# Two-layer transformer: binary-weight attention, mixture of experts, coupling network, squared-score attention

A Trainium2 kernel in raw Bass, and a series of changes to it. Each change is traced through the code, then its result is given.

The program normalizes 8 batches of 512 rows and runs attention, an expert mixture, a coupling network and a second attention, with semaphores written by hand. In `attention1` the sync queue loads `xs`, the tensor engine projects it in `q_k` and `values`, the scalar engine copies each `q_k` projection to `full`, and the vector engine casts it to the first bf16 part. The GpSimd engine subtracts out two more parts in `split_one`, and the sync queue's `stack` copies the parts into `qs` and `ks`, adding `STACK` = 192 to `stack_a` or `stack_b` per batch. Scores are squared, masked and weighed, and `divide`, `finish_step` and `result` turn the sums into output rows. Many buffers alternate by `par`, work for batch i + 2 is interleaved with batch i, and inside the batch loops the order between engines rests on semaphore counts that grow by a fixed amount per batch.

## The inputs

The reference program's inputs, by name, type and shape:

~~~text
L0_attn_x: float32 [8, 512, 128]
L0_attn_Wq: float32 [128, 128]
L0_attn_bq: float32 [128]
L0_attn_Wk: float32 [128, 128]
L0_attn_bk: float32 [128]
L0_attn_Wv: float32 [128, 128]
L0_attn_bv: float32 [128]
L0_attn_Wp: float32 [128, 128]
L0_attn_bp: float32 [128]
L0_ffn_gate_w: float32 [128, 8]
L0_ffn_w_gate: float32 [8, 128, 256]
L0_ffn_w_up: float32 [8, 128, 256]
L0_ffn_w_down: float32 [8, 256, 128]
L0_ffn_ws_gate: float32 [128, 256]
L0_ffn_ws_up: float32 [128, 256]
L0_ffn_ws_down: float32 [256, 128]
L1_attn_Wq: float32 [256, 128]
L1_attn_Wk: float32 [256, 128]
L1_attn_Wv: float32 [128, 128]
L1_attn_Wo: float32 [128, 128]
L1_ffn_cn_w1: float32 [128, 128]
L1_ffn_cn_b1: float32 [128]
L1_ffn_cn_w2: float32 [128, 64]
L1_ffn_cn_b2: float32 [64]
L1_ffn_cn_w3: float32 [64, 32]
L1_ffn_cn_b3: float32 [32]
L1_ffn_cn_w4: float32 [32, 1]
L1_ffn_cn_b4: float32 [1]
L1_ffn_gc_w1: float32 [128, 64]
L1_ffn_gc_b1: float32 [64]
L1_ffn_gc_w2: float32 [64, 32]
L1_ffn_gc_b2: float32 [32]
L1_ffn_gc_w3: float32 [32, 1]
L1_ffn_gc_b3: float32 [1]
L1_ffn_adaptive_range: float32 [1]
~~~

## The kernel

This version passes the check below. Parts that the changes do not touch are left out, as marked.

~~~python
from contextlib import ExitStack
import numpy as np
import concourse.bass as bass
from concourse import mybir
F32 = mybir.dt.float32
BF16 = mybir.dt.bfloat16
U32 = mybir.dt.uint32
ALU = mybir.AluOpType
ACT = mybir.ActivationFunctionType
AX_X = mybir.AxisListType.X
P = 128
C = 128
B, T = 8, 512
TT = T // P
NT = B * TT
H, DH = 16, 8
DQ1 = 16
GH = 4
NG = H // GH
STRIP = P // GH
NCOMP = C + H
STEPS = NG * TT
PAIRS = ((0, 0), (0, 1), (1, 0), (1, 1), (0, 2), (2, 0))
KROWS = 96
EPS_LN = 1e-5
EXPERTS, DFF = 8, 256
CHUNKS = DFF // P
EPS_L1 = 1e-12
def wait(engine, semaphore, count):
    if isinstance(count, int) and count <= 0:
        return
    engine.wait_ge(semaphore, count)
# ... lines 33 to 52 left out
CONST_COLS = 3 * P + NG * NCOMP + P + EXPERTS * EXPERTS
def build_program(nc, io):
    with ExitStack() as whole:
        def keep(name, shape, dt=F32):
            return whole.enter_context(nc.sbuf_tensor(name, shape, dt))
        S = {}
        S["bank"] = [whole.enter_context(nc.psum_tensor(f"bank{i}", [P, T], F32)) for i in range(2)]
        S["quad"] = whole.enter_context(nc.psum_tensor("quad", [P, 4, T], F32))
        S["av"] = whole.enter_context(nc.psum_tensor("av", [P, T], F32))
        S["misc"] = whole.enter_context(nc.psum_tensor("misc", [P, T], F32))
# ... lines 63 to 86 left out
def prepare_weights(nc, io, S):
    names = ("Wq", "Wk", "Wv", "Wp")
    with ExitStack() as ctx:
        def sb(name, shape, dt=F32):
            return ctx.enter_context(nc.sbuf_tensor(name, shape, dt))
        def sem(name):
            return ctx.enter_context(nc.semaphore(name))
# ... lines 94 to 113 left out
        def _(sp):
            sp.dma_start(S["const"][:, :], io["shape_constants"]).then_inc(loaded, 16)
            for n, name in enumerate(names):
                if n >= 2:
                    sp.dma_start(w[:, n, :], io["L0_attn_" + name]).then_inc(loaded, 32)
                    continue
                for f in range(2):
                    rows = slice(64 * f, 64 * (f + 1))
                    sp.dma_start(w[rows, n, :], io["L0_attn_" + name][rows, :].rearrange("(h d) c -> d h c", d=DH))\
                      .then_inc(loaded, 16)
                    sp.dma_start(S["bqk"][rows, n:n + 1],
                                 io["L0_attn_bq" if n == 0 else "L0_attn_bk"][rows].rearrange("(h d o) -> d h o", d=DH, o=1),
                                 allow_slow_non_contiguous=True)\
                      .then_inc(small, 16)
            sp.dma_start(S["bv"][:, :], io["L0_attn_bv"].rearrange("(o c) -> o c", o=1).broadcast_to([P, C])).then_inc(small, 16)
            sp.dma_start(S["bp"][:, :], io["L0_attn_bp"].rearrange("(o c) -> o c", o=1).broadcast_to([P, C])).then_inc(small, 16)
            for n, name in enumerate(("Wq", "Wk")):
                for k in range(2):
                    src = io["L1_attn_" + name][k * P:(k + 1) * P, :].rearrange("(h d) c -> d h c", d=DQ1)
                    sp.dma_start(w1[:, 2 * n + k, :], src).then_inc(loaded1, 16)
            for n, name in enumerate(("Wv", "Wo")):
                sp.dma_start(w1[:, 4 + n, :], io["L1_attn_" + name]).then_inc(loaded1, 16)
            sp.wait_ge(small, 96)
        @block.scalar
        def _(act):
            act.wait_ge(loaded, 16 * 9)
            act.activation(sign[:, :, :], w[:, :, :], ACT.Sign).then_inc(signed, 1)
            act.wait_ge(turned, 1)
            act.activation(S["w1T"][:, 0:T], S["quad"][:, 0, :], ACT.Copy)
            act.activation(S["w1T"][:, T:], S["quad"][:, 1, 0:2 * P], ACT.Copy)
            act.wait_ge(turned, 2)
            act.activation(S["wT"][:, :], S["misc"][:, :], ACT.Copy).then_inc(copied, 1)
        @block.vector
        def _(dve):
            dve.wait_ge(loaded, 16 * 9)
            dve.tensor_reduce(alpha[:, 0:4], w[:, :, :], AX_X, ALU.add, apply_absolute_value=True).then_inc(summed, 1)
            dve.wait_ge(signed, 1)
            dve.tensor_tensor(diff[:, :, :], sign[:, :, :], w[:, :, :], ALU.subtract).then_inc(differed, 1)
            dve.wait_ge(summed, 1)
            dve.tensor_scalar(alpha[:, 4:8], alpha[:, 0:4], 1.0 / C, None, ALU.mult).then_inc(meaned, 1)
            dve.wait_ge(differed, 1)
            dve.tensor_tensor(binary[:, :, :], w[:, :, :], diff[:, :, :], ALU.add).then_inc(rebuilt, 1)
            dve.wait_ge(rebuilt, 1)
            dve.wait_ge(meaned, 1)
            dve.tensor_tensor(scaled[:, :, :], binary[:, :, :], alpha[:, 4:8, None].broadcast_to([P, 4, C]), ALU.mult).then_inc(multiplied, 1)
        @block.tensor
        def _(pe):
            pe.wait_ge(loaded, 16 * 9)
            pe.wait_ge(loaded1, 16 * 6)
            for n in range(6):
                last = pe.transpose(S["quad"][:, n // 4, (n % 4) * P:(n % 4 + 1) * P], w1[:, n, :], S["ident"])
            last.then_inc(turned, 1)
            pe.wait_ge(multiplied, 1)
            for n in range(4):
                last = pe.transpose(S["misc"][:, n * P:(n + 1) * P], scaled[:, n, :], S["ident"])
            last.then_inc(turned, 1)
def layer_norm(nc, io, S, tag, source):
    x, xnT = S["x"], S["xnT"]
    with ExitStack() as ctx:
        def sb(name, shape, dt=F32):
            return ctx.enter_context(nc.sbuf_tensor(f"{tag}_{name}", shape, dt))
        def sem(name):
            return ctx.enter_context(nc.semaphore(f"{tag}_{name}"))
# ... lines 177 to 197 left out
        def tiles(c):
            return slice(TT * c, TT * (c + 1))
        if source is not None:
            @block.sync
            def _(sp):
                xv = source.rearrange("b (t p) c -> b p t c", p=P)
                for c in range(B):
                    sp.dma_start(x[:, tiles(c), :], xv[c]).then_inc(loaded[c], 16)
# ... lines 206 to 230 left out
        def _(act):
            for c in range(B):
                act.wait_ge(centred, c + 1)
                if c >= 2:
                    act.wait_ge(spread, c - 1)
                act.activation(sq[:, c % 2], xc[:, tiles(c), :], ACT.Square).then_inc(squared, 1)
            act.wait_ge(shifted, 1)
            act.activation(std[:, :], vare[:, :], ACT.Sqrt).then_inc(rooted, 1)
            for c in range(B):
                act.wait_ge(turned, c + 1)
                act.activation(xnT[:, T * c:T * (c + 1)], S["bank"][c % 2][:, :], ACT.Copy).then_inc(stored, 1)
        @block.tensor
        def _(pe):
            for c in range(B):
                pe.wait_ge(scaled, c + 1)
                if c >= 2:
                    pe.wait_ge(stored, c - 1)
                for t in range(TT):
                    last = pe.transpose(S["bank"][c % 2][:, t * P:(t + 1) * P], xc[:, TT * c + t, :], S["ident"])
                last.then_inc(turned, 1)
def attention0(nc, io, S):
    scale = DH ** -0.5
    with ExitStack() as ctx:
        def sb(name, shape, dt=F32):
            return ctx.enter_context(nc.sbuf_tensor("a0_" + name, shape, dt))
        def sem(name):
            return ctx.enter_context(nc.semaphore("a0_" + name))
# ... lines 258 to 279 left out
        second = sem("second")
        split = sem("split")
        stack_a, stack_b = sem("stack_a"), sem("stack_b")
        v_read = sem("v_read")
        max_mm, max_red = sem("max_mm"), sem("max_red")
# ... lines 285 to 290 left out
        c_mm, rec, yn_done = sem("c_mm"), sem("rec"), sem("yn_done")
        yt_mm, yt_read = sem("yt_mm"), sem("yt_read")
        pr_mm, so_done, so_out = sem("pr_mm"), sem("so_done"), sem("so_out")
        bank, quad, av, misc = S["bank"], S["quad"], S["av"], S["misc"]
        wT = S["wT"]
        block = ctx.enter_context(nc.Block())
        STACK = 16 * 2 * len(PAIRS)
        @block.sync
        def _(sp):
            def known(value):
                return value if isinstance(value, int) else sp.snap(sp.to_reg(value))
            def load_xs(b, par, col):
                col = known(col)
                mine, used = known(16 * b), known(b - 1)
                wait(sp, xs_in, mine)
                wait(sp, v_mm, used)
                sp.dma_start(xs[par][:, :], S["xnT"][:, bass.ds(col, T)]).then_inc(xs_in, 16)
            def stack(b, par, half):
                done = stack_b if half else stack_a
                split_now, scores_now, before = known(2 * b + 2), known(64 * (b - 2) + 32 * (half + 1)), known(STACK * b)
                wait(sp, done, before)
                wait(sp, split, split_now)
                wait(sp, s_mm, scores_now)
                rows = slice(64 * half, 64 * half + 64)
                heads = slice(8 * half, 8 * half + 8)
                for n, (i, j) in enumerate(PAIRS):
                    for op, (dst, part) in enumerate(((qs, i), (ks, j))):
                        src = parts[op][rows, part, :]
                        sp.dma_start(dst[par][DH * n:DH * (n + 1), heads, :], src).then_inc(done, 16)
            def max_rows(b, par, half):
                split_now, before = known(2 * b + half + 1), known(48 * (2 * b + half))
                wait(sp, mrows, before)
                wait(sp, ns_done, split_now)
                for i in range(3):
                    sp.dma_start(qs[par][KROWS + i:KROWS + i + 1, 8 * half:8 * half + 8, :],
                                 nparts[:, i, :]).then_inc(mrows, 16)
            def store_s(b, tile0):
                tile0, summed, before = known(tile0), known(b + 1), known(16 * b)
                wait(sp, so_out, before)
                wait(sp, so_done, summed)
                sp.dma_start(S["s"][:, bass.ds(tile0, TT), :], so[:, :, :]).then_inc(so_out, 16)
            def main(i, par, n):
                max_rows(i, par, 1)
                if n <= 5:
                    load_xs(i + 2, par, (i + 2) * T)
                if n >= 1:
                    store_s(i - 1, (i - 1) * TT)
                if n <= 5:
                    stack(i + 2, par, 0)
                if n <= 6:
                    max_rows(i + 1, 1 - par, 0)
                if n <= 5:
                    stack(i + 2, par, 1)
            sp.wait_ge(cleared, 3)
            sp.wait_ge(onesset, 1)
            load_xs(0, 0, 0)
            load_xs(1, 1, T)
            for b in range(2):
                stack(b, b, 0)
                stack(b, b, 1)
            max_rows(0, 0, 0)
            main(0, 0, 0)
            main(1, 1, 1)
            with sp.Fori(1, 3) as j:
                main(j * 2, 0, 2)
                main(j * 2 + 1, 1, 3)
# ... lines 357 to 360 left out
        @block.gpsimd
        def _(pool):
            pool.memset(qs[0][:, :, :].bitcast(U32), 0).then_inc(cleared, 1)
            pool.memset(ks[0][:, :, :].bitcast(U32), 0).then_inc(cleared, 1)
            pool.memset(qs[1][:, :, :].bitcast(U32), 0).then_inc(cleared, 1)
            def split_one(b, op):
                f, r, pt = full[op], rest[op], parts[op]
                wait(pool, qk_read, 2 * b + op + 1)
                pool.tensor_tensor(r[:, :], f[:, :], pt[:, 0, :], ALU.subtract).then_inc(rested, 1)
                pool.tensor_tensor(pt[:, 1, :], f[:, :], pt[:, 0, :], ALU.subtract).then_inc(second, 1)
                wait(pool, rested, 2 * b + op + 1)
                wait(pool, second, 2 * b + op + 1)
                pool.tensor_tensor(pt[:, 2, :], r[:, :], pt[:, 1, :], ALU.subtract).then_inc(split, 1)
            for b in range(2):
                for op in range(2):
                    split_one(b, op)
            for i in range(2):
                for op in range(2):
                    split_one(i + 2, op)
            with pool.Fori(1, 3) as j:
                for n in range(2):
                    for op in range(2):
                        split_one(j * 2 + n + 2, op)
        @block.tensor
        def _(pe):
            def q_k(b, par, op):
                if op == 0:
                    wait(pe, xs_in, 16 * (b + 1))
                pe.matmul(misc[:, :], wT[:, op * C:(op + 1) * C], xs[par][:, :], start=True, stop=True)\
                  .then_inc(k_mm if op else q_mm, 1)
            def values(b, par):
                for t in range(TT):
                    last = pe.matmul(misc[:, t * P:(t + 1) * P], xs[par][:, t * P:(t + 1) * P], wT[:, 2 * C:3 * C],
                                     start=True, stop=True)
                last.then_inc(v_mm, 1)
            def max_tile(b, par, u):
                h, qt = u // TT, u % TT
                if u == 0:
                    wait(pe, stack_a, STACK * (b + 1))
                if u == 32:
                    wait(pe, stack_b, STACK * (b + 1))
                if u % 2 == 0:
                    wait(pe, max_red, 32 * b + u // 2 - 1)
# ... lines 404 to 440 left out
            def turn_y(b):
                wait(pe, yn_done, 2 * b + 2)
                for t in range(TT):
                    last = pe.transpose(misc[:, t * P:(t + 1) * P], yn[:, t, :], S["ident"])
                last.then_inc(yt_mm, 1)
            def project(b):
                wait(pe, yt_read, b + 1)
# ... lines 448 to 461 left out
            def main(i, par, n):
                for t in range(STEPS):
                    for j in range(GH):
                        score(i, par, t, j)
                        if n <= 6:
                            max_tile(i + 1, 1 - par, 4 * t + j)
                    if t >= 1:
                        weigh(i, par, t - 1)
                    elif n >= 1:
                        weigh(i - 1, 1 - par, STEPS - 1)
                    if t == 1:
                        wait(pe, so_done, i - 1)
                        wait(pe, ns_done, 2 * i + 1)
                        max_turn(i, 1)
                    if t == 2 and n <= 5:
                        wait(pe, ns_done, 2 * i + 2)
                        q_k(i + 2, par, 0)
                    if t == 3 and n <= 5:
                        wait(pe, qk_read, 2 * i + 5)
                        q_k(i + 2, par, 1)
                    if t == 4 and n <= 6:
                        wait(pe, qk_read, 2 * i + 6) if n <= 5 else wait(pe, ns_done, 2 * i + 2)
                        values(i + 1, 1 - par)
                    if 5 <= t <= 8 and n >= 1:
                        if t == 5:
                            wait(pe, v_read, i + 2) if n <= 6 else wait(pe, ns_done, 2 * i + 2)
                        finish_step(i - 1, 1 - par, t - 5, n)
                    if t == 9 and n <= 6:
                        wait(pe, so_done, i) if n >= 1 else wait(pe, v_read, i + 2)
                        max_turn(i + 1, 0)
            q_k(0, 0, 0)
# ... lines 493 to 511 left out
            weigh(7, 1, STEPS - 1)
            pe.wait_ge(so_done, 7)
            for k in range(4):
                finish_step(7, 1, k, 8)
        @block.scalar
        def _(act):
            def read_qk(b, op):
                wait(act, k_mm if op else q_mm, b + 1)
                wait(act, stack_b, STACK * b)
                wait(act, split, 2 * b - 1 + op)
                act.activation(full[op][:, :], misc[:, :], ACT.Identity, bias=S["bqk"][:, op:op + 1])
                act.activation(parts[op][:, 0, :], misc[:, :], ACT.Identity, bias=S["bqk"][:, op:op + 1])\
# ... lines 524 to 535 left out
            def read_yT(b):
                wait(act, yt_mm, b + 1)
                wait(act, pr_mm, b)
                act.activation(yT[:, :], misc[:, :], ACT.Copy).then_inc(yt_read, 1)
            def main(i, par, n):
                for t in range(STEPS):
                    exps(i, t)
                    if t == 0 and n >= 1:
                        read_o(i - 1, 1 - par, NG - 1)
                    if t > 0 and t % TT == 0:
                        read_o(i, par, t // TT - 1)
                    if t == 2 and n <= 5:
                        read_qk(i + 2, 0)
                    if t == 3 and n <= 5:
                        read_qk(i + 2, 1)
                    if t == 7 and n >= 1:
                        read_yT(i - 1)
# ... lines 553 to 565 left out
        def _(dve):
# ... lines 567 to 600 left out
            def divide(b, pair):
# ... lines 602 to 606 left out
                if pair == 0:
                    wait(dve, yt_mm, b)
                dve.tensor_tensor(yn[:, 2 * pair:2 * pair + 2, :].rearrange("p k (h d) -> p k h d", d=DH),
                                  m[:, :, 0:C].rearrange("p k (h d) -> p k h d", d=DH),
                                  rden[:, :, :, None].broadcast_to([P, 2, H, DH]), ALU.mult).then_inc(yn_done, 1)
            def read_s(b):
                wait(dve, pr_mm, b + 1)
                wait(dve, so_out, 16 * b)
                dve.tensor_tensor(so[:, :, :], misc[:, :].rearrange("p (t c) -> p t c", t=TT),
                                  S["bp"][:, None, :].broadcast_to([P, TT, C]), ALU.add).then_inc(so_done, 1)
            def main(i, par, n):
                for t in range(STEPS):
                    if n <= 6:
                        maxima(i + 1, 2 * t)
                        maxima(i + 1, 2 * t + 1)
                    if t == 1:
                        split_max(i, 1)
                    if t == 4 and n <= 6:
                        read_v(i + 1, 1 - par)
                    if t in (5, 6) and n >= 1:
                        divide(i - 1, t - 5)
                    if t == 8 and n >= 1:
                        read_s(i - 1)
                    if t == 9 and n <= 6:
                        split_max(i + 1, 0)
# ... lines 632 to 645 left out
def route(nc, io, S):
    E = EXPERTS
    with ExitStack() as ctx:
        def sb(name, shape, dt=F32):
            return ctx.enter_context(nc.sbuf_tensor("r_" + name, shape, dt))
        def sem(name):
            return ctx.enter_context(nc.semaphore("r_" + name))
# ... lines 653 to 671 left out
        def _(sp):
            sp.dma_start(gate[:, :], io["L0_ffn_gate_w"]).then_inc(loaded, 16)
        @block.tensor
        def _(pe):
            pe.wait_ge(loaded, 16)
            for t in range(NT):
                last = pe.matmul(S["misc"][:, E * t:E * (t + 1)], S["xnT"][:, P * t:P * (t + 1)], gate[:, :],
                                 start=True, stop=True)
            last.then_inc(scored, 1)
        @block.scalar
        def _(act):
            act.wait_ge(step, 2)
            act.activation(expo[:, :, :], shifted[:, :, :], ACT.Exp).then_inc(exponents, 1)
# ... lines 685 to 721 left out
def moe(nc, io, S):
    E = EXPERTS
    UNITS = CHUNKS * (E + 1)
    with ExitStack() as ctx:
        def sb(name, shape, dt=F32):
            return ctx.enter_context(nc.sbuf_tensor("m_" + name, shape, dt))
        def sem(name):
            return ctx.enter_context(nc.semaphore("m_" + name))
# ... lines 730 to 755 left out
        def _(sp):
            def known(value):
                return value if isinstance(value, int) else sp.snap(sp.to_reg(value))
# ... lines 759 to 772 left out
            def store(b, par):
                tile0, before, done = known(b * TT), known(16 * b), known(b + 1)
                wait(sp, x_out, before)
                wait(sp, x_done, done)
                sp.dma_start(S["x"][:, bass.ds(tile0, TT), :], xo[par][:, :, :]).then_inc(x_out, 16)
            load(0, 0)
# ... lines 779 to 836 left out
        def _(act):
            def sequence(b, par):
                for u in range(UNITS):
                    wait(act, g_mm, UNITS * b + u + 1)
                    wait(act, h_done, UNITS * b + u - 1)
                    act.activation(act_g[u % 2][:, :], gate_bank[u % 2][:, :], ACT.Silu).then_inc(silu_done, 1)
                wait(act, d_mm, UNITS * (b + 1))
                wait(act, prod_done, b)
                act.activation(gated[:, :, :], out_bank(par).rearrange("p (t c) -> p t c", t=TT), ACT.Silu).then_inc(out_silu, 1)
            sequence(0, 0)
            sequence(1, 1)
            with act.Fori(1, B // 2) as j:
                for par in range(2):
                    sequence(j * 2 + par, par)
        @block.vector
        def _(dve):
            def weigh(b, par, e):
                wait(dve, wb_mm, 8 * b + e + 1)
                wait(dve, u_mm, UNITS * b + 2 * e if e >= 2 else UNITS * b - 2 + 2 * e - 0)
                dve.tensor_tensor(xw[e % 2][:, :], wb_bank[:, :], xs[par][:, :], ALU.mult).then_inc(xw_done, 1)
            def finish(b, par):
                wait(dve, out_silu, b + 1)
                dve.tensor_tensor(prod[:, :, :], gated[:, :, :], st[par][:, :, :], ALU.mult).then_inc(prod_done, 1)
                wait(dve, prod_done, b + 1)
                wait(dve, x_out, 16 * (b - 1))
                dve.tensor_tensor(xo[par][:, :, :], prod[:, :, :], xt[par][:, :, :], ALU.add).then_inc(x_done, 1)
            def sequence(b, par):
                wait(dve, inputs_in, 64 * (b + 1))
# ... lines 865 to 877 left out
def coupling(nc, io, S):
    CYCLES = 3
    D2, D3 = C // 2, C // 4
    with ExitStack() as ctx:
        def sb(name, shape, dt=F32):
            return ctx.enter_context(nc.sbuf_tensor("c_" + name, shape, dt))
        def sem(name):
            return ctx.enter_context(nc.semaphore("c_" + name))
# ... lines 886 to 913 left out
        def _(sp):
            n = 0
            for dst, name, rows in ((w1, "cn_w1", C), (w2, "cn_w2", C), (w3, "cn_w3", D2), (w4, "cn_w4", D3),
                                    (v1, "gc_w1", C), (v2, "gc_w2", D2), (v3, "gc_w3", D3)):
                if rows < C:
                    sp.wait_ge(zeroed, 1)
                sp.dma_start(dst[0:rows, :], io["L1_ffn_" + name]).then_inc(loaded, 16)
            for k, name, rows in ((B1, "cn_b1", C), (B2, "cn_b2", D2), (B3, "cn_b3", D3), (G1, "gc_b1", D2), (G2, "gc_b2", D3)):
                sp.dma_start(bias[0:rows, k:k + 1], io["L1_ffn_" + name].rearrange("(c o) -> c o", o=1)).then_inc(loaded, 16)
            for k, name in ((B4, "cn_b4"), (G3, "gc_b3"), (AR, "adaptive_range")):
                sp.dma_start(bias[:, k:k + 1], io["L1_ffn_" + name].rearrange("(o c) -> o c", o=1).broadcast_to([P, 1]))\
                  .then_inc(loaded, 16)
        LOADED = 16 * 15
        @block.gpsimd
        def _(pool):
            for n, a in enumerate((w3, w4, v2, v3, bias, g1, g2)):
                last = pool.memset(a[:, :], 0.0)
            last.then_inc(zeroed, 1)
            pool.memset(h2[:, :], 0.0)
            pool.memset(h3[:, :], 0.0).then_inc(prepared, 1)
            for t in range(B):
                pool.tensor_copy(out[:, cols(t)], S["xnT"][:, cols(t)]).then_inc(copied, 1)
        def item(n):
            return n % B
# ... lines 938 to 986 left out
        def _(act):
# ... lines 988 to 1014 left out
            cycle(0, True)
            with act.Fori(1, CYCLES) as c:
                cycle(c, False)
            for k in range(3):
# ... lines 1019 to 1025 left out
        def _(dve):
# ... lines 1027 to 1050 left out
            for t in range(B):
                update(t, t)
            with dve.Fori(1, CYCLES) as c:
                for t in range(B):
                    update(c * B + t, t)
            for t in range(B):
                dve.wait_ge(turned, t + 1)
                dve.tensor_copy(S["s"][:, TT * t:TT * (t + 1), :], bank[t % 2][:, :].rearrange("p (m c) -> p m c", m=TT))\
                   .then_inc(stored, 1)
def attention1(nc, io, S):
    with ExitStack() as ctx:
        def sb(name, shape, dt=F32):
            return ctx.enter_context(nc.sbuf_tensor("a1_" + name, shape, dt))
        def sem(name):
            return ctx.enter_context(nc.semaphore("a1_" + name))
        xs = [sb(f"xs{i}", [C, T]) for i in range(2)]
        full = [sb(f"full{i}", [P, T]) for i in range(2)]
        rest = [sb(f"rest{i}", [P, T]) for i in range(2)]
        parts = [sb(f"parts{i}", [P, 3, T], BF16) for i in range(2)]
        qs = [sb(f"qs{i}", [KROWS, H, T], BF16) for i in range(2)]
        ks = [sb(f"ks{i}", [KROWS, H, T], BF16) for i in range(2)]
        va = [sb(f"va{i}", [P, TT, H, STRIP]) for i in range(2)]
        vext = [sb(f"vext{i}", [P, TT, NCOMP]) for i in range(2)]
        probs = sb("probs", [P, 8, T])
        osb = [sb(f"osb{i}", [P, NG, T]) for i in range(2)]
        den = sb("den", [P, 2, H])
        rden = sb("rden", [P, 2, H])
        yn = sb("yn", [P, TT, C])
        yT = sb("yT", [C, T])
        xg = sb("xg", [P, 2, TT, C])
        prod = sb("prod", [P, TT, C])
        so = sb("so", [P, TT, C])
        zeroed, filled = sem("zeroed"), sem("filled")
        xs_in, xg_in = sem("xs_in"), sem("xg_in")
        qk_mm, qk_read, qk_cast = sem("qk_mm"), sem("qk_read"), sem("qk_cast")
        rested, second, split = sem("rested"), sem("second"), sem("split")
        stack_a, stack_b = sem("stack_a"), sem("stack_b")
        v_mm, v_read = sem("v_mm"), sem("v_read")
        s_mm, squared, masked = sem("s_mm"), sem("squared"), sem("masked")
        av_mm, o_read = sem("av_mm"), sem("o_read")
        c_mm, floored, rec, yn_done = sem("c_mm"), sem("floored"), sem("rec"), sem("yn_done")
        yt_mm, yt_read = sem("yt_mm"), sem("yt_read")
        pr_mm, prod_done, so_done, so_out = sem("pr_mm"), sem("prod_done"), sem("so_done"), sem("so_out")
        quad, av, misc = S["quad"], S["av"], S["bank"][0]
        misc2 = S["bank"][1]
        block = ctx.enter_context(nc.Block())
        STACK = 16 * 2 * len(PAIRS)
        @block.sync
        def _(sp):
            def known(value):
                return value if isinstance(value, int) else sp.snap(sp.to_reg(value))
            def load_xs(b, par):
                col, mine, used, projected = known(b * T), known(16 * b), known(b - 1), known(4 * (b - 1))
                wait(sp, xs_in, mine)
                wait(sp, qk_mm, projected)
                wait(sp, v_mm, used)
                sp.dma_start(xs[par][:, :], S["xnT"][:, bass.ds(col, T)]).then_inc(xs_in, 16)
            def load_xg(b):
                tile0, mine, used = known(b * TT), known(32 * b), known(b)
                wait(sp, xg_in, mine)
                wait(sp, so_done, used)
                sp.dma_start(xg[:, 0], S["x"][:, bass.ds(tile0, TT), :]).then_inc(xg_in, 16)
                sp.dma_start(xg[:, 1], S["s"][:, bass.ds(tile0, TT), :]).then_inc(xg_in, 16)
            def stack(b, par, half):
                done = stack_b if half else stack_a
                split_now, scores_now, before = known(4 * b + 2 + 2 * half), known(64 * (b - 2) + 32 * (half + 1)), known(STACK * b)
                wait(sp, done, before)
                wait(sp, split, split_now)
                wait(sp, s_mm, scores_now)
                heads = slice(8 * half, 8 * half + 8)
                for n, (i, j) in enumerate(PAIRS):
                    for op, (dst, part) in enumerate(((qs, i), (ks, j))):
                        sp.dma_start(dst[par][DQ1 * n:DQ1 * (n + 1), heads, :], parts[op][:, part, :]).then_inc(done, 16)
            def store(b):
                row, summed, before = known(b), known(b + 1), known(16 * b)
                wait(sp, so_out, before)
                wait(sp, so_done, summed)
                sp.dma_start(io["out"].rearrange("b (t p) c -> p b t c", p=P)[:, bass.ds(row, 1), :, :],
                             so[:, :, :]).then_inc(so_out, 16)
            def main(i, par, n):
                if n <= 5:
                    load_xs(i + 2, par)
                if n >= 1:
                    store(i - 1)
                    load_xg(i)
                if n <= 5:
                    stack(i + 2, par, 0)
                    stack(i + 2, par, 1)
            load_xs(0, 0)
            load_xs(1, 1)
            load_xg(0)
            for b in range(2):
                stack(b, b, 0)
                stack(b, b, 1)
            main(0, 0, 0)
            main(1, 1, 1)
            with sp.Fori(1, B // 2 - 1) as j:
                main(j * 2, 0, 2)
                main(j * 2 + 1, 1, 3)
            main(B - 2, 0, 6)
            main(B - 1, 1, 7)
            store(B - 1)
            sp.wait_ge(so_out, 16 * B)
        @block.gpsimd
        def _(pool):
            def split_one(c, op):
                f, r, pt = full[op], rest[op], parts[op]
                wait(pool, qk_cast, c + 1)
                pool.tensor_tensor(r[:, :], f[:, :], pt[:, 0, :], ALU.subtract).then_inc(rested, 1)
                pool.tensor_tensor(pt[:, 1, :], f[:, :], pt[:, 0, :], ALU.subtract).then_inc(second, 1)
                wait(pool, rested, c + 1)
                wait(pool, second, c + 1)
                pool.tensor_tensor(pt[:, 2, :], r[:, :], pt[:, 1, :], ALU.subtract).then_inc(split, 1)
            for b in range(4):
                for k in range(4):
                    split_one(4 * b + k, k % 2)
            with pool.Fori(1, B // 2 - 1) as j:
                for n in range(2):
                    for k in range(4):
                        split_one(8 * j + (4 * (n + 2) + k), k % 2)
        @block.tensor
        def _(pe):
            def q_k(b, par, k):
                half, op = k // 2, k % 2
                if k == 0:
                    wait(pe, xs_in, 16 * (b + 1))
                w = S["wk1T"] if op else S["wq1T"]
                wait(pe, qk_read, 4 * b + k)
                pe.matmul(misc2[:, :], w[:, half * P:(half + 1) * P], xs[par][:, :], start=True, stop=True).then_inc(qk_mm, 1)
            def values(b, par):
                for t in range(TT):
                    last = pe.matmul(misc[:, t * P:(t + 1) * P], xs[par][:, t * P:(t + 1) * P], S["wv1T"],
                                     start=True, stop=True)
                last.then_inc(v_mm, 1)
            def score(b, par, t, j):
                g, kt = t // TT, t % TT
                h, n = GH * g + j, 4 * t + j
                if t == 0 and j == 0:
                    wait(pe, stack_a, STACK * (b + 1))
                if t == 8 and j == 0:
                    wait(pe, stack_b, STACK * (b + 1))
                wait(pe, squared, 64 * b + n - 3)
                pe.matmul(quad[:, n % 4, kt * P:T], ks[par][:, h, kt * P:(kt + 1) * P], qs[par][:, h, kt * P:T],
# ... lines 1194 to 1205 left out
            def gather(b, par, pair):
                if pair == 0:
                    wait(pe, o_read, 4 * b + 4)
                for k in range(2):
                    t = 2 * pair + k
                    for kt in range(t + 1):
                        pe.matmul(misc[:, k * NCOMP:(k + 1) * NCOMP], S["tri"] if kt == t else S["ones"], vext[par][:, kt, :],
                                  start=(kt == 0), stop=False)
                    for g in range(NG):
# ... lines 1215 to 1217 left out
            def finish_step(i, par, k):
# ... lines 1219 to 1223 left out
                elif k == 2:
                    wait(pe, yn_done, 2 * i + 2)
                    for t in range(TT):
                        last = pe.transpose(misc[:, t * P:(t + 1) * P], yn[:, t, :], S["ident"])
                    last.then_inc(yt_mm, 1)
                else:
                    wait(pe, yt_read, i + 1)
                    for t in range(TT):
                        last = pe.matmul(misc[:, t * P:(t + 1) * P], yT[:, t * P:(t + 1) * P], S["wo1T"],
                                         start=True, stop=True)
                    last.then_inc(pr_mm, 1)
            def main(i, par, n):
                for t in range(STEPS):
                    for j in range(GH):
                        score(i, par, t, j)
                    if t >= 1:
                        weigh(i, par, t - 1)
                    elif n >= 1:
                        weigh(i - 1, 1 - par, STEPS - 1)
                    if n <= 5 and t in (1, 2, 11, 12):
                        q_k(i + 2, par, t - 1 if t < 8 else t - 9)
                    if 3 <= t <= 6 and n >= 1:
                        if t == 3:
                            wait(pe, v_read, 2 * i + 2)
                        finish_step(i - 1, 1 - par, t - 3)
                    if t == 7 and n <= 6:
                        wait(pe, prod_done, i) if n >= 1 else wait(pe, v_read, 2 * i + 2)
                        values(i + 1, 1 - par)
            for b in range(2):
                for k in range(4):
                    q_k(b, b, k)
            values(0, 0)
            main(0, 0, 0)
            main(1, 1, 1)
            with pe.Fori(1, B // 2 - 1) as j:
                main(j * 2, 0, 2)
                main(j * 2 + 1, 1, 3)
            main(B - 2, 0, 6)
            main(B - 1, 1, 7)
            weigh(B - 1, 1, STEPS - 1)
            for k in range(4):
                if k == 0:
                    pe.wait_ge(prod_done, B - 1)
                finish_step(B - 1, 1, k)
        @block.scalar
        def _(act):
            def read_qk(b, k):
                half, op = k // 2, k % 2
                wait(act, qk_mm, 4 * b + k + 1)
                wait(act, split, 4 * b + k - 1)
                act.activation(full[op][:, :], misc2[:, :], ACT.Copy).then_inc(qk_read, 1)
            def squares(b, t):
                kt = t % TT
# ... lines 1277 to 1287 left out
            def read_yT(b):
                wait(act, yt_mm, b + 1)
                wait(act, pr_mm, b)
                act.activation(yT[:, :], misc[:, :], ACT.Copy).then_inc(yt_read, 1)
            def main(i, par, n):
                for t in range(STEPS):
                    squares(i, t)
                    if t == 0 and n >= 1:
                        read_o(i - 1, 1 - par, NG - 1)
                    if t > 0 and t % TT == 0:
                        read_o(i, par, t // TT - 1)
                    if n <= 5 and t in (1, 2, 11, 12):
                        read_qk(i + 2, t - 1 if t < 8 else t - 9)
                    if t == 5 and n >= 1:
                        read_yT(i - 1)
# ... lines 1303 to 1306 left out
            main(1, 1, 1)
            with act.Fori(1, B // 2 - 1) as j:
                main(j * 2, 0, 2)
                main(j * 2 + 1, 1, 3)
            main(B - 2, 0, 6)
            main(B - 1, 1, 7)
            read_o(B - 1, 1, NG - 1)
            read_yT(B - 1)
        @block.vector
        def _(dve):
            for i in range(2):
                dve.memset(va[i][:, :, :, :].bitcast(U32), 0).then_inc(zeroed, 1)
            for i in range(2):
                dve.memset(vext[i][:, :, C:NCOMP], 1.0)
            dve.wait_ge(zeroed, 2)
            for i in range(2):
                dve.memset(va[i][:, :, :, DH:DH + 1], 1.0).then_inc(filled, 1)
            dve.wait_ge(filled, 2)
            def cast(b, k):
                half, op = k // 2, k % 2
                wait(dve, qk_read, 4 * b + k + 1)
                if half == 0:
                    wait(dve, stack_b, STACK * b)
                else:
                    wait(dve, stack_a, STACK * (b + 1))
                dve.tensor_copy(parts[op][:, 0, :], full[op][:, :]).then_inc(qk_cast, 1)
            def mask(b, t):
                kt = t % TT
                for j in range(GH):
                    n = 4 * t + j
                    block_ = probs[:, n % 8, kt * P:(kt + 1) * P]
                    wait(dve, squared, 64 * b + n + 1)
                    dve.tensor_tensor(block_, block_, S["tri"], ALU.mult).then_inc(masked, 1)
            def read_v(b, par):
                wait(dve, v_mm, b + 1)
                wait(dve, av_mm, 16 * (b - 1))
                wait(dve, c_mm, 2 * (b - 1))
                dve.tensor_copy(va[par][:, :, :, 0:DH], misc[:, :].rearrange("p (t h d) -> p t h d", t=TT, d=DH)).then_inc(v_read, 1)
                dve.tensor_copy(vext[par][:, :, 0:C], misc[:, :].rearrange("p (t c) -> p t c", t=TT)).then_inc(v_read, 1)
            def divide(b, pair):
                c = 2 * b + pair + 1
                wait(dve, c_mm, c)
                m = misc[:, 0:2 * NCOMP].rearrange("p (k n) -> p k n", k=2)
                dve.tensor_scalar(den[:, :, :], m[:, :, C:NCOMP], 2 * EPS_L1, None, ALU.add).then_inc(floored, 1)
                wait(dve, floored, c)
                dve.reciprocal(rden[:, :, :], den[:, :, :]).then_inc(rec, 1)
                wait(dve, rec, c)
                if pair == 0:
                    wait(dve, yt_mm, b)
                dve.tensor_tensor(yn[:, 2 * pair:2 * pair + 2, :].rearrange("p k (h d) -> p k h d", d=DH),
                                  m[:, :, 0:C].rearrange("p k (h d) -> p k h d", d=DH),
                                  rden[:, :, :, None].broadcast_to([P, 2, H, DH]), ALU.mult).then_inc(yn_done, 1)
            def result(b):
                wait(dve, pr_mm, b + 1)
                wait(dve, xg_in, 32 * (b + 1))
                dve.tensor_tensor(prod[:, :, :], misc[:, :].rearrange("p (t c) -> p t c", t=TT), xg[:, 1], ALU.mult).then_inc(prod_done, 1)
                wait(dve, prod_done, b + 1)
                wait(dve, so_out, 16 * b)
                dve.tensor_tensor(so[:, :, :], prod[:, :, :], xg[:, 0], ALU.add).then_inc(so_done, 1)
            def main(i, par, n):
                for t in range(STEPS):
                    mask(i, t)
                    if n <= 5 and t in (1, 2, 11, 12):
                        cast(i + 2, t - 1 if t < 8 else t - 9)
                    if t in (3, 4) and n >= 1:
                        divide(i - 1, t - 3)
                    if t == 6 and n >= 1:
                        result(i - 1)
                    if t == 7 and n <= 6:
                        read_v(i + 1, 1 - par)
# ... lines 1377 to 1381 left out
            main(1, 1, 1)
            with dve.Fori(1, B // 2 - 1) as j:
                main(j * 2, 0, 2)
                main(j * 2 + 1, 1, 3)
# ... lines 1386 to 1390 left out
_INS = ["L0_attn_x", "L0_attn_Wq", "L0_attn_bq", "L0_attn_Wk", "L0_attn_bk", "L0_attn_Wv", "L0_attn_bv", "L0_attn_Wp",
# ... lines 1392 to 1396 left out
def kernel(**inputs):
    import concourse.bacc as bacc
    from concourse.bass_utils import run_bass_kernel_spmd
    nc = bacc.Bacc("TRN2", target_bir_lowering=False, num_devices=1)
# ... lines 1401 to 1403 left out
    for name, a in arrays.items():
        io[name[3:]] = nc.dram_tensor(name, a.shape, mybir.dt.from_np(a.dtype), kind="ExternalInput").ap()
    io["out"] = nc.dram_tensor("out_0", (B, T, C), F32, kind="ExternalOutput").ap()
# ... lines 1407 to 1410 left out
~~~

## The check

Each version is built for the chip and then run in the instruction-level simulator with its race detector on. The run must end, and the outputs must be finite and agree with the reference within bounds. A version can fail by a data race (a PSUM bank conflict among them), a semaphore race, a deadlock, NaN or inf, wrong values, a read of memory that it has not written, or a refusal by the build. The simulator fills memory that was never written with NaN and refuses most reads of bytes that still belong to an earlier tile.

## Change 1, to the kernel above

~~~diff
--- before.py
+++ after.py
@@ -1065,8 +1065,8 @@
             return ctx.enter_context(nc.semaphore("a1_" + name))
         xs = [sb(f"xs{i}", [C, T]) for i in range(2)]
         full = [sb(f"full{i}", [P, T]) for i in range(2)]
-        rest = [sb(f"rest{i}", [P, T]) for i in range(2)]
-        parts = [sb(f"parts{i}", [P, 3, T], BF16) for i in range(2)]
+        rest = sb("rest", [P, T])
+        parts = [sb(f"parts{i}", [P, 3, T], BF16) for i in range(4)]
         qs = [sb(f"qs{i}", [KROWS, H, T], BF16) for i in range(2)]
         ks = [sb(f"ks{i}", [KROWS, H, T], BF16) for i in range(2)]
         va = [sb(f"va{i}", [P, TT, H, STRIP]) for i in range(2)]
@@ -1076,9 +1076,9 @@
         den = sb("den", [P, 2, H])
         rden = sb("rden", [P, 2, H])
         yn = sb("yn", [P, TT, C])
-        yT = sb("yT", [C, T])
+        yT = S["wT"]
         xg = sb("xg", [P, 2, TT, C])
-        prod = sb("prod", [P, TT, C])
+        prod = yn
         so = sb("so", [P, TT, C])
         zeroed, filled = sem("zeroed"), sem("filled")
         xs_in, xg_in = sem("xs_in"), sem("xg_in")
@@ -1120,7 +1120,7 @@
                 heads = slice(8 * half, 8 * half + 8)
                 for n, (i, j) in enumerate(PAIRS):
                     for op, (dst, part) in enumerate(((qs, i), (ks, j))):
-                        sp.dma_start(dst[par][DQ1 * n:DQ1 * (n + 1), heads, :], parts[op][:, part, :]).then_inc(done, 16)
+                        sp.dma_start(dst[par][DQ1 * n:DQ1 * (n + 1), heads, :], parts[2 * half + op][:, part, :]).then_inc(done, 16)
             def store(b):
                 row, summed, before = known(b), known(b + 1), known(16 * b)
                 wait(sp, so_out, before)
@@ -1129,33 +1129,39 @@
                              so[:, :, :]).then_inc(so_out, 16)
             def main(i, par, n):
                 if n <= 5:
-                    load_xs(i + 2, par)
+                    stack(i + 2, par, 0)
                 if n >= 1:
                     store(i - 1)
                     load_xg(i)
+                if n <= 4:
+                    load_xs(i + 3, 1 - par)
                 if n <= 5:
-                    stack(i + 2, par, 0)
                     stack(i + 2, par, 1)
             load_xs(0, 0)
             load_xs(1, 1)
             load_xg(0)
-            for b in range(2):
-                stack(b, b, 0)
-                stack(b, b, 1)
+            stack(0, 0, 0)
+            stack(0, 0, 1)
+            load_xs(2, 0)
+            stack(1, 1, 0)
+            stack(1, 1, 1)
             main(0, 0, 0)
             main(1, 1, 1)
-            with sp.Fori(1, B // 2 - 1) as j:
+            with sp.Fori(1, B // 2 - 2) as j:
                 main(j * 2, 0, 2)
                 main(j * 2 + 1, 1, 3)
+            main(B - 4, 0, 4)
+            main(B - 3, 1, 5)
             main(B - 2, 0, 6)
             main(B - 1, 1, 7)
             store(B - 1)
             sp.wait_ge(so_out, 16 * B)
         @block.gpsimd
         def _(pool):
-            def split_one(c, op):
-                f, r, pt = full[op], rest[op], parts[op]
+            def split_one(c, k):
+                f, r, pt = full[k % 2], rest, parts[k]
                 wait(pool, qk_cast, c + 1)
+                wait(pool, split, c)
                 pool.tensor_tensor(r[:, :], f[:, :], pt[:, 0, :], ALU.subtract).then_inc(rested, 1)
                 pool.tensor_tensor(pt[:, 1, :], f[:, :], pt[:, 0, :], ALU.subtract).then_inc(second, 1)
                 wait(pool, rested, c + 1)
@@ -1163,11 +1169,11 @@
                 pool.tensor_tensor(pt[:, 2, :], r[:, :], pt[:, 1, :], ALU.subtract).then_inc(split, 1)
             for b in range(4):
                 for k in range(4):
-                    split_one(4 * b + k, k % 2)
+                    split_one(4 * b + k, k)
             with pool.Fori(1, B // 2 - 1) as j:
                 for n in range(2):
                     for k in range(4):
-                        split_one(8 * j + (4 * (n + 2) + k), k % 2)
+                        split_one(8 * j + (4 * (n + 2) + k), k)
         @block.tensor
         def _(pe):
             def q_k(b, par, k):
@@ -1252,7 +1258,8 @@
             for b in range(2):
                 for k in range(4):
                     q_k(b, b, k)
-            values(0, 0)
+                if b == 0:
+                    values(0, 0)
             main(0, 0, 0)
             main(1, 1, 1)
             with pe.Fori(1, B // 2 - 1) as j:
@@ -1325,11 +1332,8 @@
             def cast(b, k):
                 half, op = k // 2, k % 2
                 wait(dve, qk_read, 4 * b + k + 1)
-                if half == 0:
-                    wait(dve, stack_b, STACK * b)
-                else:
-                    wait(dve, stack_a, STACK * (b + 1))
-                dve.tensor_copy(parts[op][:, 0, :], full[op][:, :]).then_inc(qk_cast, 1)
+                wait(dve, stack_b if half else stack_a, STACK * b)
+                dve.tensor_copy(parts[k][:, 0, :], full[op][:, :]).then_inc(qk_cast, 1)
             def mask(b, t):
                 kt = t % TT
                 for j in range(GH):
@@ -1352,7 +1356,7 @@
                 dve.reciprocal(rden[:, :, :], den[:, :, :]).then_inc(rec, 1)
                 wait(dve, rec, c)
                 if pair == 0:
-                    wait(dve, yt_mm, b)
+                    wait(dve, so_done, b)
                 dve.tensor_tensor(yn[:, 2 * pair:2 * pair + 2, :].rearrange("p k (h d) -> p k h d", d=DH),
                                   m[:, :, 0:C].rearrange("p k (h d) -> p k h d", d=DH),
                                   rden[:, :, :, None].broadcast_to([P, 2, H, DH]), ALU.mult).then_inc(yn_done, 1)
~~~

The change shares one `rest` in `attention1`, gives `parts` four buffers, aliases `yT` to `S["wT"]` and `prod` to `yn`, issues `load_xs` a batch earlier and adjusts the waits. Two things are to be checked: whether every reader of `yn`, as `prod` too, finishes before `divide` rewrites it, and whether `load_xs(2, 0)` between the first stacks can always get its `v_mm` count.

`divide` writes `yn` in two halves. The transposes of `finish_step` at `k == 2` read it, and `result`, through `prod`, overwrites it and then reads it in the addition into `so`. That addition carries `.then_inc(so_done, 1)`, one per batch, and the write of `yn` in `divide(b, 0)` stands behind `wait(dve, so_done, b)`, so batch b - 1's addition has ended. Its transposes ended earlier: `so_done` b needs `prod_done` b, which needs `pr_mm` b, then `yt_read` b, then `yt_mm` b. No reader is left when `yn` is rewritten.

`load_xs(2, 0)` asks for `xs_in` 32, `qk_mm` 4 and `v_mm` 1. PE issues `values(0, 0)` right behind `q_k(0, 0, 3)`, which waits for `qk_read` 3. The third read, `read_qk(0, 2)`, needs `split` 1, from `cast(0, 0)` and the first `split_one`; the cast's stack count is `STACK * 0` and is skipped. The chain needs no DMA beyond `load_xs(0, 0)`. The two stacks ahead ask for `split` 2 and 4, batch 0's own. The count arrives while the sync queue stands still.

Verdict: it passes the check.

Result: the version passed the check.

## Change 2, on top of change 1

~~~diff
--- before.py
+++ after.py
@@ -330,9 +330,9 @@
                 wait(sp, so_done, summed)
                 sp.dma_start(S["s"][:, bass.ds(tile0, TT), :], so[:, :, :]).then_inc(so_out, 16)
             def main(i, par, n):
-                max_rows(i, par, 1)
                 if n <= 5:
                     load_xs(i + 2, par, (i + 2) * T)
+                max_rows(i, par, 1)
                 if n >= 1:
                     store_s(i - 1, (i - 1) * TT)
                 if n <= 5:
@@ -1356,7 +1356,7 @@
                 dve.reciprocal(rden[:, :, :], den[:, :, :]).then_inc(rec, 1)
                 wait(dve, rec, c)
                 if pair == 0:
-                    wait(dve, so_done, b)
+                    wait(dve, yt_mm, b)
                 dve.tensor_tensor(yn[:, 2 * pair:2 * pair + 2, :].rearrange("p k (h d) -> p k h d", d=DH),
                                   m[:, :, 0:C].rearrange("p k (h d) -> p k h d", d=DH),
                                   rden[:, :, :, None].broadcast_to([P, 2, H, DH]), ALU.mult).then_inc(yn_done, 1)
~~~

The change issues `load_xs` before `max_rows` in `attention0`'s `main`, and makes `divide` in `attention1` wait on `yt_mm` instead of `so_done`. Two things are to be checked: whether `result` has finished reading `prod`, which is `yn`, before the next batch's `divide` writes it, and whether the `v_mm` wait of the moved `load_xs` can be met before that `max_rows` has run.

`result(b - 1)` reads `prod` in its addition at `t == 6` of the vector engine's `main(b)`, and `divide(b, 0)` follows at `t == 3` of `main(b + 1)` on the same queue. Before `divide` writes `yn` it issues the `tensor_scalar` that raises `floored`, waits for 2b + 1, issues the `reciprocal` that raises `rec`, and waits for 2b + 1. The Trainium skill's page "VectorE: DVE Perf Modes" measures a same-engine read-after-write hazard as gone with a semaphore or one intervening DVE op, and an op whose output has landed has also read its inputs; here two ops and two waits lie between. The addition has read `prod`. `wait(dve, yt_mm, b)` covers the transposes.

The moved `load_xs` waits for `v_mm` i + 1. PE issues `values` for batch i at `t == 4` of `main(i - 1)`; batch 0's stands ahead of `main(0, 0, 0)`, whose `wait(pe, v_read, i + 2)` at `t == 9` already needs two batches. `max_rows(i, par, 1)` waits for `ns_done` 2i + 2, from `split_max(i, 1)`, which works on `max_turn(i, 1)` at `t == 1` of `main(i)`, later on PE. The `v_mm` count cannot depend on that `max_rows`.

Verdict: it passes the check.

Result: the version passed the check.

## Change 3, on top of change 1

~~~diff
--- before.py
+++ after.py
@@ -330,9 +330,9 @@
                 wait(sp, so_done, summed)
                 sp.dma_start(S["s"][:, bass.ds(tile0, TT), :], so[:, :, :]).then_inc(so_out, 16)
             def main(i, par, n):
-                max_rows(i, par, 1)
                 if n <= 5:
                     load_xs(i + 2, par, (i + 2) * T)
+                max_rows(i, par, 1)
                 if n >= 1:
                     store_s(i - 1, (i - 1) * TT)
                 if n <= 5:
@@ -1129,7 +1129,7 @@
                              so[:, :, :]).then_inc(so_out, 16)
             def main(i, par, n):
                 if n <= 5:
-                    stack(i + 2, par, 0)
+                    load_xs(i + 2, par)
                 if n >= 1:
                     store(i - 1)
                     load_xg(i)
~~~

The change issues `load_xs` before `max_rows` in `attention0`, and puts `load_xs(i + 2, par)` in place of `stack(i + 2, par, 0)` in `attention1`'s sync `main`. Two things are to be checked: whether `stack_a` reaches `STACK * (b + 1)` for every batch that `score` processes, and whether each `load_xs` writes `xs[par]` only when no `q_k` or `values` still reads it.

`score` waits at `t == 0` for `stack_a` 192 * (b + 1). With the replaced line, `stack` with half 0 is called only for batches 0 and 1, so `stack_a` ends at 384. `cast(3, 0)` in the vector engine's `main(1, 1, 1)` needs 576, and so does the first `score` of batch 2. That would stop the program, but only from `main(1, 1, 1)` onwards; the second place breaks in `main(0, 0, 0)`.

The sync queue issues `load_xs(2, 0)` between the first stacks, and `main(0, 0, 0)` now opens with `load_xs(2, 0)` again. Each asks for `xs_in` 32, `qk_mm` 4 and `v_mm` 1, and the stacks between them ask for `split` 6 and 8, all counts of batches 0 and 1. The first load raises `xs_in` to 48, which releases `q_k(2, 0, 0)` at `t == 1` on PE, and the batch 2 projections read `xs[0]`. They raise `qk_mm` from 8 upwards, while the second load asks for 4.

No line orders the second write of `xs[0]` against those reads. The columns are the same, but the unordered write is a data race.

Verdict: it fails with a data race.

Result: the version failed with a data race.

~~~text
RaceCondition: Single-core race (core 0)
WRITE(a1_xs0) without proper synchronization with prior op READ(a1_xs0) which is PE instruction #3207, but this WRITE is only synchronized with PE instructions through #3185. The current op is SDMA packets on HWDGE queue of SP (qSPDynamicHW) engines 0,1,2,3,4,5,6,7,8,9,10,11,12,13,14,15 (#399 on engine 0).
Prior Instruction I-9364 :  PE Matmult wait:S[a1_qk_read]>=9 out=[dt.float32@bank1_set:[[512, 128], [1, 512]]] in=[dt.float32@a1_xs0_set:[[512, 128], [1, 512]], dt.float32@w1T_set+256:[[768, 128], [1, 128]]] start_tensor_calc=True stop_tensor_calc=True tile_size=(128, 128) tile_position=(0, 0)  update:S[a1_qk_mm]++1
[cut]
~~~

## Change 4, on top of change 1

~~~diff
--- before.py
+++ after.py
@@ -330,9 +330,9 @@
                 wait(sp, so_done, summed)
                 sp.dma_start(S["s"][:, bass.ds(tile0, TT), :], so[:, :, :]).then_inc(so_out, 16)
             def main(i, par, n):
-                max_rows(i, par, 1)
                 if n <= 5:
                     load_xs(i + 2, par, (i + 2) * T)
+                max_rows(i, par, 1)
                 if n >= 1:
                     store_s(i - 1, (i - 1) * TT)
                 if n <= 5:
@@ -1258,8 +1258,7 @@
             for b in range(2):
                 for k in range(4):
                     q_k(b, b, k)
-                if b == 0:
-                    values(0, 0)
+            values(0, 0)
             main(0, 0, 0)
             main(1, 1, 1)
             with pe.Fori(1, B // 2 - 1) as j:
~~~

The change issues `load_xs` before `max_rows` in `attention0`, and moves `values(0, 0)` in `attention1` after the `q_k` calls of both first batches. Two things are to be checked: whether batch 1's `q_k` calls can finish while the sync queue's `load_xs(2, 0)` waits for `v_mm`, and whether `attention0`'s moved `load_xs` overwrites `xs[par]` only after its last reader.

`q_k(1, 1, 3)` waits for `qk_read` 7, the read of `read_qk(1, 2)`, which needs `split` 5. The fifth `split` is call 4, behind `cast(1, 0)`, which waits for `stack_a` 192. `stack(0, 0, 0)` supplies all of it and stands ahead of `load_xs(2, 0)` in the sync queue; it asks only for `split` 2, since its `s_mm` count is negative and skipped. `stack(0, 0, 1)`, also ahead, asks for `split` 4. Batch 0's casts have stack counts of 0. So the four `q_k` calls of batch 1 finish, `values(0, 0)` follows, `v_mm` becomes 1, and `load_xs(2, 0)` goes on. No step of the chain waits for it.

In `attention0`, `load_xs(b, ...)` writes `xs[par]`, last used by batch b - 2, and waits for `v_mm` b - 1, which includes that batch's `values`. Its `q_k` calls come earlier on PE, ahead of `main(0, 0, 0)` for batches 0 and 1, and for the others at `t == 2` and `t == 3` of the `main` before the one that holds its `values`, and the Trainium skill's "TensorE: Matmul & The Clock Gate" has matmuls complete in program order. `max_rows` copies `nparts` to `qs` and touches no `xs`. The overwrite follows the last reader.

Verdict: it passes the check.

Result: the version passed the check.
